# A change to a kernel

A Trainium2 kernel in raw Bass for eight cores. Each change is traced through the code before it is run; then its result is given, and at the end why.

## The inputs

From the reference program:

~~~python
kernel_name = 'mk_sandwich_d1_jaxref_1024_9a4362'
~~~

The reference program's inputs, by name, type and shape, before any split over the cores:

~~~text
L0_attn_x: float32 [8, 4096, 1024]
L0_attn_W_qkv: float32 [1024, 3072]
L0_attn_W_o: float32 [1024, 1024]
L0_ffn_w1: float32 [4096, 1024]
L0_ffn_b1: float32 [4096]
L0_ffn_w2: float32 [1024, 4096]
L0_ffn_b2: float32 [1024]
L0_ffn_gamma: float32 [1024]
L0_ffn_beta: float32 [1024]
~~~

## The kernel

This version passes the check below. Parts that the changes do not touch are left out, as marked.

~~~python
import numpy as np
import contextlib
import itertools
import concourse.bass as bass
import concourse.mybir as mybir
# ... lines 6 to 17 stand in the diff
NWP = 32
NX = 5
def build(NT=4096):
    T = NT // 128
    assert T == 32
    nc = bass.Bass("TRN2", target_bir_lowering=False)
# ... lines 24 to 37 stand in the diff
    base = (nc.sbuf_base - SB_BYTES + 31) // 32 * 32
    def at(name, off, shape, dt):
        return nc.alloc_sbuf_tensor_at(name, [128] + shape, dt, offset=base + off).ap()
    O_WQKV = 0
    O_WO = O_WQKV + 49152
    O_W1 = O_WO + 16384
    O_W2 = O_W1 + 32768
    O_X = O_W2 + 32768
    O_LT = O_X + NX * 4096
    O_WQT = O_LT + 4096
    O_KSQ = O_WQT + 3072
    O_H1F = O_KSQ + 4096
    O_KT = O_H1F + 8192
# ... lines 51 to 62 left out
    assert O_ST + 1792 <= SB_BYTES
    wq = at("wq", O_WQKV, [8, 1024], BF16)
# ... lines 65 to 79 stand in the diff
    vt = at("vt", O_V, [1024], BF16)
    yf = at("yf", O_Y, [8, 128], BF16)
    sbd = at("sbd", O_SBD, [8, 128], BF16)
    scT = at("scT", O_SC, [2, 8, 128], BF16)
    ksq = at("ksq", O_KSQ, [1024], F32)
    junk = at("junk", O_SC, [512], BF16)
# ... lines 86 to 93 stand in the diff
    st = at("st", O_ST, [448], F32)
    iid = at("iid", O_KSQ, [128], I32)
# ... lines 96 to 117 stand in the diff
    khs, ksd, rk = cols(16), cols(16), cols(16)
    kcm = cols(32)
    nmo = cols(8)
    acc1, acc2, tot = cols(NWP), cols(NWP), cols(2)
    wraw = cols(2)
    wm, wms, th, nth = cols(2), cols(2), cols(2), cols(2)
    am1, dq1, s1, ss1 = cols(1), cols(4), cols(1), cols(4)
    amq, am2, dq2, s2 = cols(4), cols(1), cols(2), cols(1)
    bn5, mv5, sd5, r5, nb5 = cols(12), cols(4), cols(2), cols(2), cols(2)
    def c1(ap, i):
        return ap[:, i:i + 1]
    PP = [es.enter_context(nc.psum_tensor(f"pp{i}", [128, 1024], F32)) for i in range(3)]
    PZ = es.enter_context(nc.psum_tensor("pz", [128, 1024], F32))
    PM = PZ[:, 0:512]
    PT = PM.bitcast(BF16)
    PSS = PZ[:, 512:1024]
    slots = itertools.count()
    slot = {}
    for key in (("K", 0), ("V", 0), ("K", 1), ("Q", 0, 0), ("Q", 0, 1)):
# ... lines 137 to 173 left out
    def half(n, h):
        return PP[n % 3][:, h * 512:(h + 1) * 512]
    def sem(name):
        return es.enter_context(nc.semaphore(name))
    s_fr = [sem(f"pair_emptied{i}") for i in range(3)]
    def emptied(n, h=1):
        return 2 * (n // 3) + 1 + h
    def before(n, h=1):
        return 2 * (n // 3) - 1 + h
    s_xld = [sem(f"x_loaded{i}") for i in range(NX)]
    s_xst = [sem(f"x1_stored{i}") for i in range(NX)]
    s_ost = [sem(f"out_stored{i}") for i in range(NX)]
    s_kld = [sem(f"wk_loaded{i}") for i in range(8)]
    s_old = [sem(f"wo_loaded{i}") for i in range(8)]
    s_qld, s_vld = sem("wq_loaded"), sem("wv_loaded")
    s_kc, s_osum, s_oc = sem("wk_centred"), sem("wo_summed"), sem("wo_centred")
    s_b1 = [sem(f"b1_loaded{i}") for i in range(2)]
    s_seed = sem("b1_in_psum")
    s_cst, s_iota, s_S0 = sem("constants"), sem("iota"), sem("state_zero")
# ... lines 193 to 200 stand in the diff
    s_S = sem("state_out")
    s_wld = [sem(f"piece_loaded{i}") for i in range(12)]
    s_abs, s_absv, s_lt, s_q = sem("piece_summed"), sem("piece_summed_v"), sem("piece_lt"), sem("piece_quantized")
# ... lines 204 to 213 stand in the diff
    quants_in = [0] * 8 + [2, 3] * 4 + [3, 4] * 6 + [2]
    sums = iter([("sum", k, j) for k in range(2) for j in range(NWP)])
    quantizations = iter([("quant", k, j) for k in range(2) for j in range(NWP)])
    plan = []
    for t in range(T):
        a = list(itertools.islice(sums, sums_in[t] if t < len(sums_in) else 0))
        b = list(itertools.islice(quantizations, quants_in[t] if t < len(quants_in) else 0))
        plan.append([p for both in itertools.zip_longest(a, b) for p in both if p])
    last_sum = [max(i for i in range(T) if ("sum", k, NWP - 1) in plan[i]) for k in range(2)]
    assert all(p[0] == "sum" or last_sum[p[1]] + 3 <= i for i in range(T) for p in plan[i])
    pieces = [p for row in plan for p in row]
    assert len(pieces) == 4 * NWP
    place = {p: q for q, p in enumerate(pieces)}
    by_scalar = [0 if t == 0 else 1 if t % 2 == 0 else 4 for t in range(T)]
    by_vector = {p for t, row in enumerate(plan)
                 for p in [x for x in row if x[0] == "sum"][by_scalar[t]:]}
    nsum = [sum(1 for p in pieces[:q] if p[0] == "sum" and (p in by_vector) == (r in by_vector))
            for q, r in enumerate(pieces)]
    nqua = [sum(1 for p in pieces[:q] if p[0] == "quant") for q in range(len(pieces))]
# ... lines 233 to 239 stand in the diff
        if t + 1 < T:
            turns.append(("K", t + 1))
        if t + 3 < T and on_pe(t + 3):
# ... lines 243 to 249 stand in the diff
        return (pc[:, b] if b < 4 else pc2[:, b - 4]), s_wld[b]
    def piece_landed(q):
# ... lines 252 to 274 stand in the diff
        def proj_q(u):
            for g in range(2):
                n = nQ(u, g)
                PE.wait_ge(s_fr[n % 3], before(n))
# ... lines 279 to 288 stand in the diff
        def h1_ready(u):
# ... lines 290 to 296 stand in the diff
                PE.wait_ge(s_tout, turn_no["H", f])
            for j in range(8):
                mi = PE.transpose(PT[:, j * 128:(j + 1) * 128],
                                  h1t[:, j * 128:(j + 1) * 128], ident[:])
            mi.then_inc(s_turn, 1)
        def turn_k(u):
# ... lines 303 to 305 left out
            for j in range(8):
                mi = PE.transpose(PT[:, j * 128:(j + 1) * 128],
                                  kt[:, u % 2, j * 128:(j + 1) * 128], ident[:])
            mi.then_inc(s_turn, 1)
# ... lines 310 to 314 left out
        def scores(t, g):
            n = nSC(t, g)
            PE.wait_ge(s_fr[n % 3], before(n))
            for h in range(8 * g, 8 * g + 8):
                par, j = h % 2, h // 2
                a = par * 512 + (j - 4 * g) * 128
                mi = PE.matmul(pair(n)[:, a:a + 128],
# ... lines 322 to 325 left out
            mi.then_inc(s_sc, 1)
        def attend(t):
# ... lines 328 to 338 left out
            for g in range(2):
                PE.wait_ge(s_fr[nSC(t, g) % 3], emptied(nSC(t, g)))
                for h in range(8 * g, 8 * g + 8):
                    par, j = h % 2, h // 2
                    mi = PE.matmul(pair(n)[par * 64:par * 64 + 64, j * 128:(j + 1) * 128],
# ... lines 344 to 346 left out
                mi.then_inc(s_Y, 1)
        def state(t):
            for h in range(16):
                par, j = h % 2, h // 2
                mi = PE.matmul(PSS[par * 64:par * 64 + 64, j * 64:(j + 1) * 64],
# ... lines 352 to 355 left out
            mi.then_inc(s_upd, 1)
        def out_proj(t):
            n = nWO(t)
            PE.wait_ge(s_fr[nY(t) % 3], emptied(nY(t)))
            for h in range(2):
                PE.wait_ge(s_fr[n % 3], before(n, h))
                for kk in range(8):
                    if t == 0 and h == 0:
                        PE.wait_ge(s_oc, kk + 1)
                    mi = PE.matmul(half(n, h), lhsT=yf[:, kk, :],
                                   rhs=wo[:, kk, h * 512:(h + 1) * 512],
                                   start=(kk == 0), stop=(kk == 7))
                mi.then_inc(s_wo, 1)
# ... lines 369 to 383 stand in the diff
            for h in range(2):
                if t >= 1:
# ... lines 386 to 394 stand in the diff
        turn_h1(0)
        turn_h1(1)
# ... lines 397 to 399 left out
        proj(0, nV(0), wv, s_V)
# ... lines 401 to 406 left out
        for t in range(T):
            u = t + 1
            if 2 <= u < T:
# ... lines 410 to 417 stand in the diff
                    mean(k)
            PE.wait_ge(s_tout, turn_no["K", t] + 1)
# ... lines 420 to 448 left out
    def dve_program(V):
        def ln1(t):
            xb = xs[:, t % NX]
            V.wait_ge(s_xld[t % NX], 16 * (t // NX + 1))
# ... lines 453 to 487 left out
        def centre_wo(kk):
            if kk < 4:
                V.wait_ge(s_old[kk], 16)
                V.tensor_reduce(out=c1(nmo, kk), in_=wost[:, kk], axis=AX.X, op=ALU.add)
                V.drain()
                V.tensor_scalar(out=c1(nmo, kk), in0=c1(nmo, kk), scalar1=-1.0 / D,
                                scalar2=None, op0=ALU.mult)
                V.drain()
            else:
                V.wait_ge(s_osum, kk - 3)
            V.tensor_scalar(out=wo[:, kk], in0=wost[:, kk], scalar1=c1(nmo, kk),
                            scalar2=None, op0=ALU.add).then_inc(s_oc, 1)
        def masks(t):
            if t >= 1:
                V.wait_ge(s_Y, 2 * t)
            for g in range(2):
                n = nSC(t, g)
                V.wait_ge(s_sc, 2 * t + g + 1)
                V.tensor_tensor(
# ... lines 507 to 509 left out
                    op=ALU.mult).then_inc(s_fr[n % 3], 2)
        def k_sums(t):
            V.wait_ge(s_ksq, t + 1)
            V.tensor_reduce(out=khs, in_=ksq[:].rearrange("p (h e) -> p h e", e=64),
                            axis=AX.X, op=ALU.add).then_inc(s_ksr, 1)
        def v_scaled(t):
# ... lines 516 to 518 left out
            V.drain()
            V.wait_ge(s_V, 2 * t + 2)
            V.tensor_tensor(out=vt[:].rearrange("p (h e) -> p h e", e=64),
                            in0=pair(n).rearrange("p (h e) -> p h e", e=64),
                            in1=rk.unsqueeze(-1).broadcast_to([128, 16, 64]),
                            op=ALU.mult).then_inc(s_fr[n % 3], 2)
        def quant_piece(p):
# ... lines 526 to 537 stand in the diff
            q = place[p]
            buf, s_ld = piece_buf(q)
            V.wait_ge(s_ld, piece_landed(q))
            V.tensor_reduce(out=c1((acc1, acc2)[p[1]], p[2]), in_=buf, axis=AX.X, op=ALU.add,
                            apply_absolute_value=True).then_inc(s_absv, 1)
        def w_total(k):
            for s_done, mine in ((s_abs, False), (s_absv, True)):
                V.wait_ge(s_done, sum(1 for p in pieces if p[0] == "sum" and p[1] <= k
                                      and (p in by_vector) == mine))
            V.tensor_reduce(out=c1(tot, k), in_=(acc1, acc2)[k], axis=AX.X,
                            op=ALU.add).then_inc(s_tot, 1)
        def w_threshold(k):
# ... lines 550 to 552 left out
            V.drain()
# ... lines 554 to 559 left out
            V.drain().then_inc(s_th, 1)
        def front_a(t):
            V.wait_ge(s_xld[(T + t) % NX], 16 * ((T + t) // NX + 1))
# ... lines 563 to 565 left out
            V.scalar_tensor_tensor(out=h4[:], in0=xs[:, (T + t) % NX], scalar=c1(mv3, 2 * t),
                                   in1=gam[:], op0=ALU.subtract, op1=ALU.mult)
            V.drain()
# ... lines 569 to 575 stand in the diff
            V.drain()
            V.tensor_scalar(out=am1, in0=am1, scalar1=EPS, scalar2=None, op0=ALU.max)
            V.drain()
            V.reciprocal(out=s1, in_=am1)
            V.tensor_scalar(out=c1(dq1, t % 4), in0=am1, scalar1=c1(wms, 0), scalar2=None,
                            op0=ALU.mult)
            V.drain()
            V.tensor_scalar(out=s1, in0=s1, scalar1=127.0, scalar2=None, op0=ALU.mult)
            V.reciprocal(out=c1(ss1, t % 4), in_=c1(dq1, t % 4))
# ... lines 585 to 596 stand in the diff
            V.tensor_reduce(out=c1(amq, s), in_=gsb[:, s * 1024:(s + 1) * 1024], axis=AX.X,
                            op=ALU.max, apply_absolute_value=True)
        def quant2(t):
            V.drain()
            V.tensor_reduce(out=am2, in_=amq, axis=AX.X, op=ALU.max)
            V.drain()
            V.tensor_scalar(out=am2, in0=am2, scalar1=EPS, scalar2=None, op0=ALU.max)
            V.drain()
            V.reciprocal(out=s2, in_=am2)
            V.tensor_scalar(out=c1(dq2, t % 2), in0=am2, scalar1=c1(wms, 1), scalar2=None,
# ... lines 607 to 622 stand in the diff
                V.wait_ge(s_gbl[2], 16)
            for h in range(2):
                hh = slice(h * 512, (h + 1) * 512)
                V.wait_ge(s_f2, 2 * t + h + 1)
                V.scalar_tensor_tensor(out=z[:, hh], in0=PZ[:, hh], scalar=c1(dq2, t % 2),
                                       in1=b2b[:, hh], op0=ALU.mult,
                                       op1=ALU.add).then_inc(s_z, 1)
                if h == 0 and 3 <= t + 3 < T:
                    ln3(t + 3, True)
            V.drain()
            for h in range(2):
                V.bn_stats(out=bn5[:, 6 * h:6 * h + 6], in_=z[:, h * 512:(h + 1) * 512])
            V.drain()
            V.bn_aggr(out=mv5[:, 2 * (t % 2):2 * (t % 2) + 2], in_=bn5[:]).then_inc(s_bn5, 1)
        def ln5_r(t):
# ... lines 638 to 640 left out
            V.drain()
            V.tensor_scalar(out=c1(nb5, p), in0=c1(mv5, 2 * p), scalar1=c1(r5, p),
                            scalar2=-1.0, op0=ALU.mult, op1=ALU.mult).then_inc(s_r5, 1)
        def final(t):
            V.wait_ge(s_zn, t + 1)
            V.tensor_tensor(out=xs[:, (T + t) % NX], in0=zb[:, t % 2], in1=xs[:, (T + t) % NX],
# ... lines 647 to 652 stand in the diff
        V.tensor_scalar(out=mask[:], in0=iid[:], scalar1=0, scalar2=None, op0=ALU.is_ge)
        V.tensor_scalar(out=ident[:], in0=iid[:], scalar1=0, scalar2=None, op0=ALU.is_equal)
        V.drain().then_inc(s_cst, 1)
# ... lines 656 to 659 left out
        for kk in range(8):
# ... lines 661 to 664 left out
            V.drain()
            V.tensor_scalar(out=km, in0=km, scalar1=1.0 / 64, scalar2=None, op0=ALU.mult)
            V.drain()
            V.tensor_tensor(out=wk[:, kk].rearrange("p (h e) -> p h e", e=64),
                            in0=kst[:, kk].rearrange("p (h e) -> p h e", e=64),
                            in1=km.unsqueeze(-1).broadcast_to([128, 16, 64]),
                            op=ALU.subtract).then_inc(s_kc, 1)
# ... lines 672 to 674 left out
        ln1_r(2)
# ... lines 676 to 681 stand in the diff
                x1(t - 1)
# ... lines 683 to 711 left out
            for p in mine[ahead:]:
                if p[0] == "quant":
# ... lines 714 to 719 stand in the diff
            if t == T - 1:
# ... lines 721 to 748 left out
    def act_program(A):
        def ln1_sd(t):
            p = t % 2
            A.wait_ge(s_bn1, t + 1)
            A.activation(out=c1(sd1, p), in_=c1(mv1, 2 * p + 1), func=AF.Sqrt,
                         bias=epsv).then_inc(s_sd1, 1)
        def h1(t):
            A.wait_ge(s_r1, t + 1)
# ... lines 757 to 765 stand in the diff
            A.activation(out=junk[:], in_=half(n, 0), func=AF.Square, accum_out=c1(ssq, 0))
            A.drain()
            A.activation(out=b0, in_=c1(ssq, 0), func=AF.Identity, scale=1.0 / D, bias=epsv)
            A.wait_ge(s_wo, 2 * t + 2)
            A.activation(out=junk[:], in_=half(n, 1), func=AF.Square, accum_out=c1(ssq, 1))
            A.drain()
            A.activation(out=c1(sd2, t % 2), in_=c1(ssq, 1), func=AF.Sqrt, scale=1.0 / D,
                         bias=b0).then_inc(s_sd2, 1)
        def ln3_sd(t):
            A.wait_ge(s_bn3, t + 1)
            A.activation(out=c1(sd3, t % 2), in_=c1(mv3, 2 * t + 1), func=AF.Sqrt,
                         scale=1.0 + EPS, bias=eps2v).then_inc(s_sd3, 1)
        def k_out(t):
# ... lines 779 to 781 left out
            for h in range(2):
                A.wait_ge(s_K, 2 * t + h + 1)
                A.copy(out=kt[:, t % 2, h * 512:(h + 1) * 512],
                       in_=half(n, h)).then_inc(s_fr[n % 3], 1)
# ... lines 786 to 791 left out
        def q_out(u, g):
            n = nQ(u, g)
            A.wait_ge(s_Q, u + g + 1)
            A.copy(out=qf[:, :, 4 * g:4 * g + 4, :],
                   in_=pair(n)[:].rearrange("p (m a n) -> p a m n", m=4, a=2)
                   ).then_inc(s_fr[n % 3], 2)
# ... lines 798 to 804 stand in the diff
                ci = A.copy(out=c1(wraw, key[1]), in_=PM[:, 0:1])
            ci.then_inc(s_tout, 1)
        def k_sd(t):
            A.wait_ge(s_ksr, t + 1)
            A.activation(out=ksd, in_=khs, func=AF.Sqrt, scale=1.0 / 64,
                         bias=epsv).then_inc(s_ksd, 1)
# ... lines 811 to 823 left out
        def piece_sum(p):
            q = place[p]
            buf, s_ld = piece_buf(q)
            A.wait_ge(s_ld, piece_landed(q))
            A.activation(out=buf, in_=buf, func=AF.Abs,
                         accum_out=c1((acc1, acc2)[p[1]], p[2])).then_inc(s_abs, 1)
        def gelu(t, s):
# ... lines 831 to 837 stand in the diff
            n = nF(t, s)
            if t == 0 and s <= 1:
                A.wait_ge(s_b1[s], 16)
            A.wait_ge(s_xq1, t + 1)
# ... lines 842 to 847 stand in the diff
            A.activation(out=c1(sd5, p), in_=c1(mv5, 2 * p + 1), func=AF.Sqrt,
                         bias=epsv).then_inc(s_sd5, 1)
        def zn(t):
            p = t % 2
            A.wait_ge(s_r5, t + 1)
            A.activation(out=zb[:, p], in_=zb[:, p], func=AF.Identity, scale=c1(r5, p),
                         bias=c1(nb5, p)).then_inc(s_zn, 1)
        def wo_sum(kk):
            A.wait_ge(s_old[kk], 16)
            A.activation(out=wojk[:], in_=wost[:, kk], func=AF.Identity,
                         scale=-1.0 / D, accum_out=c1(nmo, kk)).then_inc(s_osum, 1)
            A.drain()
# ... lines 860 to 929 left out
        gelu(0, 3)
# ... lines 931 to 936 stand in the diff
                    ln3_sd(t + 2)
# ... lines 938 to 943 left out
            if t + 1 < T:
                for s in range(1, 4):
# ... lines 946 to 958 stand in the diff
        def store_x1(t):
# ... lines 960 to 972 stand in the diff
            SP.dma_start(out=kst[:, kk],
                         in_=wqkv_h[kk * 128:(kk + 1) * 128, 1024:2048]).then_inc(s_kld[kk], 16)
        load(2)
        load(3)
# ... lines 977 to 1015 stand in the diff
                             ).then_inc(s_ost[(t - 1) % NX], 16)
                if t + 3 < T:
                    if t == 1:
                        SP.wait_ge(s_xst[(T - 1) % NX], 16 * ((T - 1) // NX + 1))
                    else:
# ... lines 1021 to 1033 stand in the diff
    def pool_program(GP):
        GP.iota(out=iid[:], pattern=[[1, 128]], base=0, channel_multiplier=-1)
        GP.drain().then_inc(s_iota, 1)
        wsrc = wqkv_h.rearrange("(c p) n -> p c n", p=128)
        GP.wait_ge(s_kld[5], 16)
        GP.dma_start(out=wv[:], in_=wsrc[:, :, 2048:3072]).then_inc(s_vld, 16)
        GP.dma_start(out=wq[:], in_=wsrc[:, :, 0:1024]).then_inc(s_qld, 16)
        for kk in range(8):
            GP.dma_start(out=wost[:, kk], in_=wo_h[kk * 128:(kk + 1) * 128, :]
                         ).then_inc(s_old[kk], 16)
        def below(p):
            q = place[p]
            j = nqua[q]
            GP.wait_ge(s_th, p[1] + 1)
            buf, s_ld = piece_buf(q)
            GP.wait_ge(s_ld, piece_landed(q))
            if j >= 2:
# ... lines 1051 to 1075 stand in the diff
                GP.wait_ge(s_K, 2 * T)
                GP.dma_start(out=b1b[:, 0:1024], in_=b1_h[:, 0:1024].partition_broadcast(128)
                             ).then_inc(s_b1[0], 16)
                GP.dma_start(out=b1b[:, 1024:HID], in_=b1_h[:, 1024:HID].partition_broadcast(128)
                             ).then_inc(s_b1[1], 16)
            GP.dma_start(out=dst[:], in_=src.partition_broadcast(128)).then_inc(s_gbl[k], 16)
# ... lines 1082 to 1088 left out
def kernel(L0_attn_x, L0_attn_W_qkv, L0_attn_W_o, L0_ffn_w1, L0_ffn_b1,
           L0_ffn_w2, L0_ffn_b2, L0_ffn_gamma, L0_ffn_beta):
# ... lines 1091 to 1102 stand in the diff
    }
    in_maps = [{"x": np.ascontiguousarray(x[b]), **common} for b in range(B)]
    res = run_bass_kernel_spmd(nc, in_maps, core_ids=list(range(B)))
    return np.stack([res.results[b]["out"] for b in range(B)], axis=0)
~~~

## The check

Each version is built for the chip and then run in the instruction-level simulator with its race detector on. The run must end, and the outputs must be finite and agree with the reference within bounds. A version can fail by a data race, a semaphore race, a deadlock, NaN or inf, wrong values, a read of memory that it has not written, or a refusal by the build. The simulator fills memory that was never written with NaN and refuses most reads of bytes that still belong to an earlier tile.

## Change 1, to the kernel above

~~~diff
--- before.py
+++ after.py
@@ -6,12 +6,14 @@
 from concourse.bass_utils import run_bass_kernel_spmd
 F32 = mybir.dt.float32
 BF16 = mybir.dt.bfloat16
+F16 = mybir.dt.float16
 FP8 = mybir.dt.float8e4
 I32 = mybir.dt.int32
 AF = mybir.ActivationFunctionType
 ALU = mybir.AluOpType
 AX = mybir.AxisListType
 M32 = 12582912.0
+M16 = 1536.0
 EPS = 1e-5
 D = 1024
 HID = 4096
@@ -24,14 +26,17 @@
     x_h = nc.dram_tensor("x", [NT, D], F32, kind="ExternalInput").ap()
     wqkv_h = nc.dram_tensor("w_qkv", [D, 3 * D], F32, kind="ExternalInput").ap()
     wo_h = nc.dram_tensor("w_o", [D, D], F32, kind="ExternalInput").ap()
-    w1_h = nc.dram_tensor("w1", [HID, D], F32, kind="ExternalInput").ap()
+    w1_h = nc.dram_tensor("w1p", [HID, D], F32, kind="ExternalInput").ap()
     b1_h = nc.dram_tensor("b1", [1, HID], F32, kind="ExternalInput").ap()
-    w2_h = nc.dram_tensor("w2", [D, HID], F32, kind="ExternalInput").ap()
+    w2_h = nc.dram_tensor("w2p", [HID, D], F32, kind="ExternalInput").ap()
     b2_h = nc.dram_tensor("b2", [1, D], F32, kind="ExternalInput").ap()
     gamma_h = nc.dram_tensor("gamma", [1, D], F32, kind="ExternalInput").ap()
     beta_h = nc.dram_tensor("beta", [1, D], F32, kind="ExternalInput").ap()
     out_h = nc.dram_tensor("out", [NT, D], F32, kind="ExternalOutput").ap()
     x1_h = nc.dram_tensor("x1s", [NT, D], F32, kind="Internal").ap()
+    h1s_h = nc.dram_tensor("h1s", [T, 128, 512], F32, kind="Internal").ap()
+    xq1s_h = nc.dram_tensor("xq1s", [T, 128, 512], F32, kind="Internal").ap()
+    xq2s_h = nc.dram_tensor("xq2s", [4 * T, 128, 512], F32, kind="Internal").ap()
     es = contextlib.ExitStack()
     SB_BYTES = 212768
     arena = es.enter_context(nc.sbuf_tensor("arena", [128, SB_BYTES // 4], F32))
@@ -65,15 +70,15 @@
     wk = at("wk", O_WQKV + 16384, [8, 1024], BF16)
     wv = at("wv", O_WQKV + 32768, [8, 1024], BF16)
     wo = at("wo", O_WO, [8, 1024], BF16)
-    w1p = at("w1p", O_W1, [4, HID], BF16)
-    w1q = w1p.bitcast(FP8).rearrange("p b (n e) -> p b n e", e=2)
-    w2p = at("w2p", O_W2, [16, D], BF16)
-    w2q = w2p.bitcast(FP8).rearrange("p b (n e) -> p b n e", e=2)
+    w1q = at("w1q", O_W1, [8, HID], FP8)
+    w2q = at("w2q", O_W2, [32, D], FP8)
     kst = at("kst", O_W1, [8, 1024], F32)
     wost = at("wost", O_W2, [8, 1024], F32)
     xs = at("xs", O_X, [NX, 1024], F32)
     h1t = at("h1t", O_H1T, [1024], BF16)
-    h1f = at("h1f", O_H1F, [4, 8, 128], BF16)
+    h1f = at("h1f", O_H1F, [4, 1024], BF16)
+    h1f_w = h1f.bitcast(F32)
+    h1t_w = h1t.bitcast(F32)
     kt = at("kt", O_KT, [2, 1024], BF16)
     kf = at("kf", O_KF, [8, 128], BF16)
     qf = at("qf", O_QF, [2, 8, 128], BF16)
@@ -86,8 +91,7 @@
     pc = at("pc", O_PC, [4, 1024], F32)
     pc2 = at("pc2", O_W2, [8, 1024], F32)
     lt = at("lt", O_LT, [2, 1024], BF16)
-    wqtp = at("wqtp", O_WQT, [3, 512], BF16)
-    wqt = wqtp.bitcast(FP8).rearrange("p i (n e) -> p i n e", e=2)
+    blk = at("blk", O_WQT, [512], F32)
     mask = at("mask", O_MASK, [128], BF16)
     ident = at("ident", O_IDENT, [128], BF16)
     ones = at("ones", O_ONES, [128], F32)
@@ -96,22 +100,27 @@
     wojk = at("wojk", O_LT, [1024], BF16)
     gsb = at("gsb", O_WQKV, [4096], F32)
     b1b = at("b1b", O_WQKV + 16384, [HID], F32)
-    xq2f = at("xq2f", O_WQKV + 32768, [2, 32, 128], BF16)
-    xq2t = at("xq2t", O_WO, [4096], BF16)
+    xq2f = at("xq2f", O_WQKV + 32768, [2, 4, 1024], BF16)
+    xq2f_w = xq2f.bitcast(F32)
+    xq2t = at("xq2t", O_WO, [4, 1024], BF16)
+    xq2r, xq2t_w = xq2t.bitcast(F16), xq2t.bitcast(F32)
+    blk2 = at("blk2", O_KT, [4, 512], F32)
     zb = at("zb", O_WO + 8192, [2, 1024], F32)
     gam = at("gam", O_PC, [1024], F32)
     bet = at("bet", O_PC + 4096, [1024], F32)
     b2b = at("b2b", O_PC + 8192, [1024], F32)
     h4 = at("h4", O_PC + 12288, [1024], F32)
-    xq1t = [at("xq1t0", O_LT, [1024], BF16), at("xq1t1", O_KSQ, [1024], BF16)]
-    xq1f = [at("xq1f0", O_WQT, [8, 128], BF16), at("xq1f1", O_H1F, [8, 128], BF16)]
+    xq1t = at("xq1t", O_LT, [1024], BF16)
+    xq1t_w = xq1t.bitcast(F32)
+    xq1f = [at("xq1f0", O_LT + 2048, [1024], BF16), at("xq1f1", O_H1F, [1024], BF16)]
+    xq1f_w = [x.bitcast(F32) for x in xq1f]
     _sc = [0]
     def cols(n):
         a = _sc[0]
         _sc[0] += n
         assert _sc[0] <= 448
         return st[:, a:a + n]
-    epsv, eps2v = cols(1), cols(1)
+    epsv, eps2v, m16v = cols(1), cols(1), cols(1)
     bn1, mv1, sd1, r1, nb1 = cols(12), cols(4), cols(2), cols(2), cols(2)
     ssq, b0, sd2, r2 = cols(2), cols(1), cols(2), cols(1)
     bn3, mv3, sd3, c3 = cols(12), cols(2 * T), cols(2), cols(T)
@@ -193,8 +202,8 @@
     s_bn1, s_sd1, s_r1, s_h1 = sem("ln1_stats"), sem("ln1_sd"), sem("ln1_r"), sem("h1")
     s_sd2, s_bn3, s_sd3 = sem("ln2_sd"), sem("ln3_stats"), sem("ln3_sd")
     s_ksq, s_ksr, s_ksd = sem("k_squares"), sem("k_sums"), sem("k_sd")
-    s_h1tp = [sem(f"h1_transposed{i}") for i in range(2)]
-    s_wtp = [sem(f"piece_transposed{i}") for i in range(3)]
+    s_h1x, s_blk = sem("h1_blocks"), sem("blocks_stored")
+    s_h1ld = [sem(f"h1_loaded{i}") for i in range(2)]
     s_turn, s_tout = sem("pe_turned"), sem("turned_out")
     s_K, s_Q, s_V = sem("pe_k"), sem("pe_q"), sem("pe_v")
     s_sc, s_Y, s_upd, s_wo = sem("pe_scores"), sem("pe_y"), sem("pe_state"), sem("pe_wo")
@@ -204,10 +213,11 @@
     s_tot, s_th = sem("w_total"), sem("w_threshold")
     s_gbl = [sem(f"affine_loaded{i}") for i in range(3)]
     s_xq1 = sem("xq1")
-    s_xq1tp = [sem(f"xq1_transposed{i}") for i in range(2)]
+    s_xq1ld = [sem(f"xq1_loaded{i}") for i in range(2)]
     s_f1, s_f2 = sem("pe_ffn1"), sem("pe_ffn2")
-    s_xq2 = sem("xq2")
-    s_xq2tp = [sem(f"xq2_transposed{i}") for i in range(4)]
+    s_s2, s_rnd, s_xq2 = sem("quant_scale2"), sem("xq2_rounded"), sem("xq2_blocks")
+    s_xq2st = [sem(f"xq2_stored{i}") for i in range(4)]
+    s_xq2ld = [sem(f"xq2_loaded{i}") for i in range(4)]
     s_z, s_bn5, s_sd5, s_r5, s_zn, s_out = (sem("z_out"), sem("ln5_stats"), sem("ln5_sd"),
                                             sem("ln5_r"), sem("zn"), sem("out_ready"))
     sums_in = [4, 7, 4, 8, 4, 8, 4, 5] + [2, 3] * 4
@@ -233,7 +243,17 @@
     def quants(t):
         return [p for p in plan[t] if p[0] == "quant"] if 0 <= t < T else []
     def on_pe(f):
-        return f < 4 or (f % 2 == 1 and f <= last_sum[1] + 3)
+        return f < 4
+    def chunk(tile, kk):
+        return tile.rearrange("p (n m e) -> p n m e", m=4, e=2)[:, :, kk // 2, kk % 2]
+    def blocks(tile):
+        return tile.rearrange("p (a m i) -> p a m i", a=4, m=4)
+    def turned(tile):
+        return tile.rearrange("p (a j m) -> p a m j", a=4, m=4)
+    def h1_chunk(u, kk):
+        if on_pe(u):
+            return h1f[:, u % 4, kk * 128:(kk + 1) * 128]
+        return chunk(h1f[:, u % 4], kk)
     turns = [("H", 0), ("H", 1), ("K", 0), ("H", 2)]
     for t in range(T):
         turns += [("mean", k) for k in range(2) if t == last_sum[k] + 2]
@@ -243,7 +263,10 @@
             turns.append(("H", t + 3))
     turn_no = {key: e for e, key in enumerate(turns)}
     def h1_landed(f):
-        return 16 * sum(1 for g in range(f + 1) if g % 2 == f % 2 and not on_pe(g))
+        return 64 * sum(1 for g in range(f + 1) if g % 2 == f % 2 and not on_pe(g))
+    nblk = sum(1 for f in range(T) if not on_pe(f))
+    def h1_blocks(f):
+        return sum(1 for g in range(f + 1) if not on_pe(g))
     early = 3 * NWP
     def piece_buf(q):
         b = q % 12 if q < early else q % 4
@@ -252,23 +275,25 @@
         return 16 * (q // 12 + 1 if q < early else early // 12 + (q - early) // 4 + 1)
     def buf_before(q):
         return q - 12 if q < early else q - 12 if q < early + 4 else q - 4
+    behind = {}
+    for q in range(12, len(pieces)):
+        behind[buf_before(q)] = q
     def piece_src(p):
         j = p[2]
-        if p[1] == 0:
-            return w1_h[j * 128:(j + 1) * 128, :]
-        return (w2_h[(j // 4) * 128:(j // 4 + 1) * 128, :]
-                .rearrange("p (e b n) -> p e b n", e=2, b=4)[:, :, j % 4, :])
+        return (w1_h, w2_h)[p[1]][j * 128:(j + 1) * 128, :]
+    def piece_dst(p):
+        j = p[2]
+        return w1q[:, j // 4, (j % 4) * 1024:(j % 4 + 1) * 1024] if p[1] == 0 else w2q[:, j]
     es.enter_context(nc.Block())
     def pe_program(PE):
         def proj(u, n, w, sem_done, halves=(0, 1)):
-            hf = h1f[:, u % 4]
             for h in halves:
                 if before(n, h) > 0:
                     PE.wait_ge(s_fr[n % 3], before(n, h))
                 for kk in range(8):
                     if u == 0 and w is wk and h == 0:
                         PE.wait_ge(s_kc, kk + 1)
-                    mi = PE.matmul(half(n, h), lhsT=hf[:, kk, :],
+                    mi = PE.matmul(half(n, h), lhsT=h1_chunk(u, kk),
                                    rhs=w[:, kk, h * 512:(h + 1) * 512],
                                    start=(kk == 0), stop=(kk == 7))
                 mi.then_inc(sem_done, 1)
@@ -279,10 +304,16 @@
                 for m in range(4):
                     f0 = (4 * g + m) * 128
                     for kk in range(8):
+                        two = h1f[:, u % 4:u % 4 + 2]
+                        if on_pe(u):
+                            rhs = two[:, :, kk * 128:(kk + 1) * 128]
+                        else:
+                            rhs = two.rearrange("p t (n m e) -> p t n m e", m=4,
+                                                e=2)[:, :, :, kk // 2, kk % 2]
                         mi = PE.matmul(pair(n)[:, m * 256:(m + 1) * 256]
                                        .rearrange("p (a n) -> p a n", a=2),
                                        lhsT=wq[:, kk, f0:f0 + 128],
-                                       rhs=h1f[:, u % 4:u % 4 + 2, kk, :],
+                                       rhs=rhs,
                                        start=(kk == 0), stop=(kk == 7),
                                        skip_group_check=True)
                 mi.then_inc(s_Q, 1)
@@ -290,7 +321,7 @@
             if on_pe(u):
                 PE.wait_ge(s_tout, turn_no["H", u] + 1)
             else:
-                PE.wait_ge(s_h1tp[u % 2], h1_landed(u))
+                PE.wait_ge(s_h1ld[u % 2], h1_landed(u))
         def turn_h1(f):
             PE.wait_ge(s_h1, f + 1)
             if turn_no["H", f] > 0:
@@ -369,15 +400,15 @@
         def ffn1(t, slabs):
             xf = xq1f[t % 2]
             if 0 in slabs:
-                PE.wait_ge(s_xq1tp[t % 2], 16 * (t // 2 + 1))
+                PE.wait_ge(s_xq1ld[t % 2], 64 * (t // 2 + 1))
             for s in slabs:
                 n = nF(t, s)
                 PE.wait_ge(s_seed, 4 * t + s + 1)
                 for h in range(2):
                     c0 = (2 * s + h) * 512
                     for kk in range(8):
-                        mi = PE.matmul(half(n, h), lhsT=xf[:, kk, :],
-                                       rhs=w1q[:, kk % 4, c0:c0 + 512, kk // 4],
+                        mi = PE.matmul(half(n, h), lhsT=chunk(xf, kk),
+                                       rhs=w1q[:, kk, c0:c0 + 512],
                                        start=False, stop=(kk == 7), skip_group_check=True)
                 mi.then_inc(s_f1, 1)
         def ffn2(t):
@@ -386,9 +417,10 @@
                     PE.wait_ge(s_z, 2 * (t - 1) + h + 1)
                 for kk in range(32):
                     if h == 0 and kk % 8 == 0:
-                        PE.wait_ge(s_xq2tp[kk // 8], 16 * (t + 1))
-                    mi = PE.matmul(PZ[:, h * 512:(h + 1) * 512], lhsT=xq2f[:, t % 2, kk, :],
-                                   rhs=w2q[:, kk % 16, h * 512:(h + 1) * 512, kk // 16],
+                        PE.wait_ge(s_xq2ld[kk // 8], 64 * (t + 1))
+                    mi = PE.matmul(PZ[:, h * 512:(h + 1) * 512],
+                                   lhsT=chunk(xq2f[:, t % 2, kk // 8], kk % 8),
+                                   rhs=w2q[:, kk, h * 512:(h + 1) * 512],
                                    start=(kk == 0), stop=(kk == 31))
                 mi.then_inc(s_f2, 1)
         PE.wait_ge(s_cst, 2)
@@ -410,8 +442,7 @@
                 h1_ready(u)
                 proj(u, nK(u), wk, s_K)
             if u == T:
-                for k in range(3):
-                    PE.wait_ge(s_wtp[k], 16 * len(range(k, 2 * NWP, 3)))
+                PE.wait_ge(s_q, 2 * NWP)
                 ffn1(0, [0])
             for k in range(2):
                 if t == last_sum[k] + 2:
@@ -526,12 +557,8 @@
             q = place[p]
             j = nqua[q]
             V.wait_ge(s_lt, j + 1)
-            if j >= 3:
-                V.wait_ge(s_wtp[j % 3], 16 * (j // 3))
-            V.scalar_tensor_tensor(out=wqt[:, j % 3].rearrange("p n e -> p e n"),
-                                   in0=piece_buf(q)[0].rearrange("p (e n) -> p e n", e=2),
-                                   scalar=c1(th, p[1]),
-                                   in1=lt[:, j % 2].rearrange("p (e n) -> p e n", e=2),
+            V.scalar_tensor_tensor(out=piece_dst(p), in0=piece_buf(q)[0],
+                                   scalar=c1(th, p[1]), in1=lt[:, j % 2],
                                    op0=ALU.is_gt, op1=ALU.subtract,
                                    saturate=False).then_inc(s_q, 1)
         def piece_sum_v(p):
@@ -569,7 +596,6 @@
             V.scalar_tensor_tensor(out=h4[:], in0=h4[:], scalar=c1(c3, t), in1=bet[:],
                                    op0=ALU.mult, op1=ALU.add)
         def front_b(t):
-            p = t % 2
             V.drain()
             V.tensor_reduce(out=am1, in_=h4[:], axis=AX.X, op=ALU.max,
                             apply_absolute_value=True)
@@ -585,12 +611,12 @@
             V.drain()
             V.tensor_scalar(out=h4[:], in0=h4[:], scalar1=s1, scalar2=M32,
                             op0=ALU.mult, op1=ALU.add)
-            if t >= 2:
-                V.wait_ge(s_xq1tp[p], 16 * (t // 2))
-            V.drain()
-            V.tensor_scalar(out=xq1t[p][:, 0:1024], in0=h4[:], scalar1=M32, scalar2=None,
+            V.drain()
+            V.tensor_scalar(out=xq1t[:], in0=h4[:], scalar1=M32, scalar2=None,
                             op0=ALU.subtract)
-            V.drain().then_inc(s_xq1, 1)
+            V.drain()
+            V.wait_ge(s_blk, 16 * (nblk + t))
+            V.transpose(out=turned(blk), in_=blocks(xq1t_w)).then_inc(s_xq1, 1)
         def absmax(t, s):
             n = nF(t, s)
             V.wait_ge(s_fr[n % 3], emptied(n))
@@ -607,16 +633,15 @@
                             op0=ALU.mult)
             V.drain()
             V.tensor_scalar(out=s2, in0=s2, scalar1=127.0, scalar2=None, op0=ALU.mult)
-            V.drain()
+            V.drain().then_inc(s_s2, 1)
             for s in range(4):
-                g = gsb[:, s * 1024:(s + 1) * 1024]
-                V.tensor_scalar(out=g, in0=g, scalar1=s2, scalar2=M32, op0=ALU.mult,
-                                op1=ALU.add)
+                V.wait_ge(s_rnd, 4 * t + s + 1)
+                V.tensor_scalar(out=xq2t[:, s], in0=xq2r[:, s], scalar1=M16, scalar2=None,
+                                op0=ALU.subtract)
                 V.drain()
                 if t >= 1:
-                    V.wait_ge(s_xq2tp[s], 16 * t)
-                V.tensor_scalar(out=xq2t[:, s * 1024:(s + 1) * 1024], in0=g, scalar1=M32,
-                                scalar2=None, op0=ALU.subtract).then_inc(s_xq2, 1)
+                    V.wait_ge(s_xq2st[s], 16 * t)
+                V.transpose(out=turned(blk2[:, s]), in_=blocks(xq2t_w[:, s])).then_inc(s_xq2, 1)
         def z_stats(t):
             z = zb[:, t % 2]
             if t == 0:
@@ -647,6 +672,7 @@
                             op=ALU.add).then_inc(s_out, 1)
         V.memset(epsv, EPS)
         V.memset(eps2v, EPS * EPS)
+        V.memset(m16v, M16)
         V.memset(ones[:], 1.0)
         V.drain().then_inc(s_cst, 1)
         V.wait_ge(s_iota, 1)
@@ -676,6 +702,11 @@
         V.memset(sbd[:], 0.0).then_inc(s_S0, 1)
         for kk in range(4):
             centre_wo(kk)
+        def turn_h1(f):
+            V.wait_ge(s_h1, f + 1)
+            if h1_blocks(f) > 1:
+                V.wait_ge(s_blk, 16 * (h1_blocks(f) - 1))
+            V.transpose(out=turned(blk), in_=blocks(h1t_w)).then_inc(s_h1x, 1)
         for t in range(T + 1):
             u, f = t + 1, t + 3
             if t >= 1:
@@ -714,6 +745,8 @@
                     quant_piece(p)
                 else:
                     piece_sum_v(p)
+            if f < T and not on_pe(f):
+                turn_h1(f)
             if t == T - 3:
                 front_a(0)
                 front_b(0)
@@ -757,9 +790,19 @@
             if t >= 1 and on_pe(t - 1):
                 A.wait_ge(s_turn, turn_no["H", t - 1] + 1)
             elif t >= 1:
-                A.wait_ge(s_h1tp[(t - 1) % 2], h1_landed(t - 1))
-            A.activation(out=h1t[:], in_=xs[:, t % NX], func=AF.Identity,
-                         scale=c1(r1, t % 2), bias=c1(nb1, t % 2)).then_inc(s_h1, 1)
+                A.wait_ge(s_h1x, h1_blocks(t - 1))
+            if on_pe(t):
+                for e in range(2):
+                    hi = A.activation(out=h1t.rearrange("p (m e a i) -> p e m a i", m=4, e=2,
+                                                        a=4)[:, e],
+                                      in_=xs[:, t % NX].rearrange("p (a m i e) -> p e m a i",
+                                                                  a=4, m=4, e=2)[:, e],
+                                      func=AF.Identity, scale=c1(r1, t % 2),
+                                      bias=c1(nb1, t % 2))
+            else:
+                hi = A.activation(out=h1t[:], in_=xs[:, t % NX], func=AF.Identity,
+                                  scale=c1(r1, t % 2), bias=c1(nb1, t % 2))
+            hi.then_inc(s_h1, 1)
         def ln2_sd(t):
             n = nWO(t)
             A.wait_ge(s_wo, 2 * t + 1)
@@ -798,7 +841,7 @@
         def turned_out(key):
             A.wait_ge(s_turn, turn_no[key] + 1)
             if key[0] == "H":
-                ci = A.copy(out=h1f[:, key[1] % 4], in_=PT.rearrange("p (j n) -> p j n", n=128))
+                ci = A.copy(out=h1f[:, key[1] % 4], in_=PT)
             elif key[0] == "K":
                 ci = A.copy(out=kf[:], in_=PT.rearrange("p (j n) -> p j n", n=128))
             else:
@@ -831,7 +874,7 @@
             n = nF(t, s)
             A.wait_ge(s_f1, 4 * t + s + 1)
             if t >= 1:
-                A.wait_ge(s_xq2, 4 * (t - 1) + s + 1)
+                A.wait_ge(s_rnd, 4 * (t - 1) + s + 1)
             A.activation(out=gsb[:, s * 1024:(s + 1) * 1024], in_=pair(n)[:], func=AF.Gelu,
                          scale=c1(dq1, t % 4)).then_inc(s_fr[n % 3], 2)
         def seed(t, s):
@@ -842,6 +885,13 @@
             A.wait_ge(s_fr[n % 3], before(n))
             A.activation(out=pair(n)[:], in_=b1b[:, s * 1024:(s + 1) * 1024],
                          func=AF.Identity, scale=c1(ss1, t % 4)).then_inc(s_seed, 1)
+        def round2(t):
+            A.wait_ge(s_s2, t + 1)
+            for s in range(4):
+                if t >= 1:
+                    A.wait_ge(s_xq2, 4 * (t - 1) + s + 1)
+                A.activation(out=xq2r[:, s], in_=gsb[:, s * 1024:(s + 1) * 1024],
+                             func=AF.Identity, scale=s2, bias=m16v).then_inc(s_rnd, 1)
         def ln5_sd(t):
             p = t % 2
             A.wait_ge(s_bn5, t + 1)
@@ -931,6 +981,7 @@
         seed(1, 1)
         ln2_sd(T - 1)
         seed(1, 2)
+        round2(0)
         for t in range(T + 1):
             if t >= 1:
                 if t + 2 < T:
@@ -946,13 +997,43 @@
                     gelu(t + 1, s)
                     if t + 2 < T:
                         seed(t + 2, s - 1)
+                round2(t + 1)
     def sp_program(SP):
         def rows(ap, t):
             return ap[t * 128:(t + 1) * 128, :]
-        def turn_xq1(t):
+        def fetch(dst, src, s_ld):
+            for q in range(4):
+                SP.dma_start(out=dst[:, q * 128:(q + 1) * 128],
+                             in_=src[q * 32:(q + 1) * 32].rearrange("i (a n) -> a i n", a=4)
+                             ).then_inc(s_ld, 16)
+        def store_xq1(t):
             SP.wait_ge(s_xq1, t + 1)
-            SP.dma_start_transpose(out=xq1f[t % 2], in_=xq1t[t % 2]
-                                   ).then_inc(s_xq1tp[t % 2], 16)
+            SP.dma_start(out=xq1s_h[t], in_=blk[:]).then_inc(s_blk, 16)
+        def fetch_xq1(t):
+            SP.wait_ge(s_blk, 16 * (nblk + t + 1))
+            fetch(xq1f_w[t % 2], xq1s_h[t], s_xq1ld[t % 2])
+        def store_h1(f):
+            SP.wait_ge(s_h1x, h1_blocks(f))
+            SP.dma_start(out=h1s_h[f], in_=blk[:]).then_inc(s_blk, 16)
+        def fetch_h1(f):
+            SP.wait_ge(s_blk, 16 * h1_blocks(f))
+            SP.wait_ge(s_V, 2 * (f - 3))
+            SP.wait_ge(s_Q, 2 * ((f - 4) // 2 + 1))
+            fetch(h1f_w[:, f % 4], h1s_h[f], s_h1ld[f % 2])
+        def store_xq2(t, s):
+            SP.wait_ge(s_xq2, 4 * t + s + 1)
+            SP.dma_start(out=xq2s_h[4 * t + s], in_=blk2[:, s]).then_inc(s_xq2st[s], 16)
+        def fetch_xq2(t, s):
+            SP.wait_ge(s_xq2st[s], 16 * (t + 1))
+            if t >= 2:
+                SP.wait_ge(s_f2, 2 * (t - 1))
+            fetch(xq2f_w[:, t % 2, s], xq2s_h[4 * t + s], s_xq2ld[s])
+        def turn_xq2(t):
+            for s in range(4):
+                store_xq2(t, s)
+                if s >= 1:
+                    fetch_xq2(t, s - 1)
+            fetch_xq2(t, 3)
         def load(x):
             SP.dma_start(out=xs[:, x % NX], in_=rows(x_h, x) if x < T else rows(x1_h, x - T)
                          ).then_inc(s_xld[x % NX], 16)
@@ -960,13 +1041,18 @@
             n = nWO(t)
             SP.wait_ge(s_fr[n % 3], emptied(n))
             SP.dma_start(out=rows(x1_h, t), in_=xs[:, t % NX]).then_inc(s_xst[t % NX], 16)
-        def turn_quant(p):
-            j = nqua[place[p]]
-            SP.wait_ge(s_q, j + 1)
-            c, b = p[2] // 4, p[2] % 4
-            dst = (w1p[:, :, p[2] * 128:(p[2] + 1) * 128] if p[1] == 0 else
-                   w2p[:, 4 * b:4 * b + 4, c * 128:(c + 1) * 128])
-            SP.dma_start_transpose(out=dst, in_=wqtp[:, j % 3]).then_inc(s_wtp[j % 3], 16)
+        def load_piece(q):
+            dst, s_ld = piece_buf(q)
+            SP.dma_start(out=dst, in_=piece_src(pieces[q])).then_inc(s_ld, 16)
+        def load_behind_sum(p):
+            o = place[p]
+            if o in behind:
+                SP.wait_ge(s_absv if p in by_vector else s_abs, nsum[o] + 1)
+                load_piece(behind[o])
+        def load_behind_quant(p):
+            if place[p] in behind:
+                SP.wait_ge(s_q, nqua[place[p]] + 1)
+                load_piece(behind[place[p]])
         load(0)
         load(1)
         for kk in range(8):
@@ -977,39 +1063,42 @@
         for t in range(T):
             f = t + 3
             if t >= 1:
+                if f - 1 < T and not on_pe(f - 1):
+                    store_h1(f - 1)
                 store_x1(t - 1)
-            for p in quants(t)[:1]:
-                turn_quant(p)
-            if t >= 1:
+                if t == 1:
+                    SP.wait_ge(s_oc, 8)
+                    for q in range(4, 12):
+                        load_piece(q)
+                for p in plan[t - 1]:
+                    if p[0] == "sum":
+                        load_behind_sum(p)
+                if f - 1 < T and not on_pe(f - 1):
+                    fetch_h1(f - 1)
                 SP.wait_ge(s_xst[(t - 1) % NX], 16 * ((t - 1) // NX + 1))
                 if t <= 3:
                     SP.wait_ge(s_bn3, t)
             load(t + 4)
-            if f < T and not on_pe(f):
-                SP.wait_ge(s_h1, f + 1)
-                SP.wait_ge(s_V, 2 * (f - 3))
-                SP.wait_ge(s_Q, 2 * ((f - 4) // 2 + 1))
-                SP.dma_start_transpose(out=h1f[:, f % 4], in_=h1t[:]
-                                       ).then_inc(s_h1tp[f % 2], 16)
-            for p in quants(t)[1:]:
-                turn_quant(p)
+            if t == 0:
+                SP.wait_ge(s_old[5], 16)
+                for q in range(4):
+                    load_piece(q)
+            for p in quants(t):
+                load_behind_quant(p)
             if t == T - 3:
-                for k in range(3):
-                    SP.wait_ge(s_wtp[k], 16 * len(range(k, 2 * NWP, 3)))
-                turn_xq1(0)
+                store_xq1(0)
+                fetch_xq1(0)
             if t == T - 1:
-                turn_xq1(1)
+                store_xq1(1)
+                fetch_xq1(1)
         store_x1(T - 1)
-        for s in range(4):
-            SP.wait_ge(s_xq2, s + 1)
-            SP.dma_start_transpose(out=xq2f[:, 0, 8 * s:8 * s + 8, :],
-                                   in_=xq2t[:, s * 1024:(s + 1) * 1024]
-                                   ).then_inc(s_xq2tp[s], 16)
+        turn_xq2(0)
         for t in range(T + 1):
             f, v = t + 2, t + 1
             if f < T:
+                store_xq1(f)
                 SP.wait_ge(s_f1, 4 * (f - 1))
-                turn_xq1(f)
+                fetch_xq1(f)
             if t >= 1:
                 SP.wait_ge(s_out, t)
                 SP.dma_start(out=rows(out_h, t - 1), in_=xs[:, (T + t - 1) % NX]
@@ -1021,13 +1110,7 @@
                         SP.wait_ge(s_ost[(t - 2) % NX], 16 * ((t - 2) // NX + 1))
                     load(T + t + 3)
             if v < T:
-                for s in range(4):
-                    SP.wait_ge(s_xq2, 4 * v + s + 1)
-                    if v >= 2:
-                        SP.wait_ge(s_f2, 2 * (v - 1))
-                    SP.dma_start_transpose(out=xq2f[:, v % 2, 8 * s:8 * s + 8, :],
-                                           in_=xq2t[:, s * 1024:(s + 1) * 1024]
-                                           ).then_inc(s_xq2tp[s], 16)
+                turn_xq2(v)
         for i in range(NX):
             SP.wait_ge(s_ost[i], 16 * len(range(i, T, NX)))
             SP.wait_ge(s_xst[i], 16 * len(range(i, T, NX)))
@@ -1051,25 +1134,9 @@
                 GP.wait_ge(s_q, j - 1)
             GP.tensor_scalar(out=lt[:, j % 2], in0=buf, scalar1=c1(nth, p[1]),
                              scalar2=None, op0=ALU.is_lt).then_inc(s_lt, 1)
-        for q, p in enumerate(pieces):
-            if q == 4:
-                GP.wait_ge(s_oc, 8)
-            if q >= 3 and pieces[q - 3][0] == "quant":
-                below(pieces[q - 3])
-            if q >= 12:
-                o = buf_before(q)
-                if pieces[o][0] == "sum":
-                    GP.wait_ge(s_absv if pieces[o] in by_vector else s_abs, nsum[o] + 1)
-                else:
-                    GP.wait_ge(s_q, nqua[o] + 1)
-            dst, s_ld = piece_buf(q)
-            if p[1] == 1:
-                dst = dst.rearrange("p (e n) -> p e n", e=2)
-            if q >= 3:
-                GP.wait_ge(piece_buf(q - 3)[1], piece_landed(q - 3))
-            GP.dma_start(out=dst, in_=piece_src(p)).then_inc(s_ld, 16)
-        for p in pieces[-3:]:
-            below(p)
+        for p in pieces:
+            if p[0] == "quant":
+                below(p)
         GP.wait_ge(s_q, 2 * NWP)
         for k, (dst, src) in enumerate(((gam, gamma_h), (bet, beta_h), (b2b, b2_h))):
             if k == 2:
@@ -1091,12 +1158,18 @@
     x = np.ascontiguousarray(np.asarray(L0_attn_x, dtype=np.float32))
     B, L, Dm = x.shape
     nc = build(NT=L)
+    w_qkv = np.asarray(L0_attn_W_qkv, dtype=np.float32)
+    w1 = np.asarray(L0_ffn_w1, dtype=np.float32)
+    w2 = np.asarray(L0_ffn_w2, dtype=np.float32)
+    w1p = w1.T.reshape(4, 4, 32, 2, 4, 1024).transpose(1, 3, 4, 0, 2, 5)
+    w2p = w2.T.reshape(4, 4, 4, 32, 2, 1024).transpose(0, 2, 4, 1, 3, 5)
     common = {
-        "w_qkv": np.ascontiguousarray(L0_attn_W_qkv, dtype=np.float32),
+        "w_qkv": np.ascontiguousarray(w_qkv.reshape(4, 4, 32, 2, 3 * D)
+                                      .transpose(1, 3, 0, 2, 4)).reshape(D, 3 * D),
         "w_o": np.ascontiguousarray(L0_attn_W_o, dtype=np.float32),
-        "w1": np.ascontiguousarray(L0_ffn_w1, dtype=np.float32),
+        "w1p": np.ascontiguousarray(w1p).reshape(HID, D),
         "b1": np.ascontiguousarray(L0_ffn_b1, dtype=np.float32).reshape(1, -1),
-        "w2": np.ascontiguousarray(L0_ffn_w2, dtype=np.float32),
+        "w2p": np.ascontiguousarray(w2p).reshape(HID, D),
         "b2": np.ascontiguousarray(L0_ffn_b2, dtype=np.float32).reshape(1, -1),
         "gamma": np.ascontiguousarray(L0_ffn_gamma, dtype=np.float32).reshape(1, -1),
         "beta": np.ascontiguousarray(L0_ffn_beta, dtype=np.float32).reshape(1, -1),
~~~

### Trace

1. Hunks in order.
 - `M16`, F16, `m16v`: rounding constant and one more column.
 - `w1p`/`w2p` host layouts; DRAM scratch `h1s`, `xq1s`, `xq2s`.
 - `w1q`/`w2q` become plain FP8 tiles, `h1f` is `[4,1024]`, and word views are added. `blk` sits at O_WQT, `blk2` at O_KT, one `xq1t` at O_LT, `xq1f[0]` at O_LT+2048.
 - Semaphores: `s_h1x`, `s_blk`, `s_h1ld`, `s_xq1ld`, `s_s2`, `s_rnd`, `s_xq2st`, `s_xq2ld`.
 - `on_pe` is now `f < 4`; `chunk`, `blocks`, `turned`, `behind`, `piece_dst`.
 - PE: operands through `chunk`, counts of 64, wait on `s_q`.
 - DVE: quantizes straight into the weights, transposes 32×32 blocks; ACT: `round2` and the split `h1`.
 - SP: stores, fetches and piece loads; Pool: `below`, no longer the piece loads.
 - Host: permuted weights.

2. Layout. Does the DVE path agree with the weights? `blocks(h1t_w)` gives word a*128+m*32+i, holding features a*256+m*64+2i+e. In quadrant q the block transpose puts token j into partition 32q+i, and `turned(blk)` puts it at word a*128+j*4+m. `fetch` takes rows 32q..32q+31 as `"i (a n) -> a i n"` into columns q*128 onward, so partition a*32+i holds word q*128+j*4+m. `chunk` reads (n, m, e) with n=32q+j, kk=2m+e. The row for chunk kk, partition a*32+i, is feature a*256+m*64+2i+e. The host's `reshape(4,4,32,2,..).transpose(1,3,0,2,4)` is (m,e,a,i): the same feature.

3. The PE path for tiles 0..3: ACT writes `(m e a i)` from `(a m i e)`, two activations with three free dims each. Transposing 128 columns at kk*128 gives partition a*32+i, the same feature. Pairs for `proj_q` start at u=0, 2, 4, ..., so a pair never mixes the two layouts; 3 is `on_pe` with 2, and 4 goes with 5.

4. FFN weights. `w1p` row order is (m,e,c,a,i), so piece j=kk*4+c goes to `w1q[:, j // 4, (j % 4) * 1024...]`: right. `w2p` is (s,m,e,a,i), so j=8s+kk goes to `w2q[:, j]`, read with `xq2f[:, t % 2, kk // 8]` and `kk % 8`: right. The tile sizes are 32768 bytes each, as before.

5. Bits. Does a pair of bf16 moved as fp32 survive? A word with a zero high half is an fp32 subnormal. The Trainium skill's page on DVE scalar operands and raw-bit mode treats subnormals as preserved through fp32 ADD, and a transpose performs no arithmetic here. Finite bf16 high halves make no NaN word. The suspicion finds no support.

6. `blk` is a single buffer. `turn_h1(4)`: `h1_blocks`=1, no wait. `turn_h1(5)` waits 16, set by the store of tile 4. Last, `turn_h1(31)` waits 16*27. `nblk`=28, so `front_b(0)` waits 448, all h1 stores; `front_b(1)` waits 464. SP `store_h1(31)` is at t=29 ahead of `store_xq1(0)` in that trip, so no cycle. `fetch` waits for the full store count before reading DRAM.

7. `h1f` slot reuse: `fetch_h1(f)` waits `s_V` ≥ 2(f-3), which is V through tile f-4, and `s_Q` of the pair with f-4; f=4 gives 2 and 2. Sharing of `s_h1ld[f%2]`: could tile f+2's increments meet tile f's wait? The fetch of f+2 follows `store_x1(f-1)`, hence PE's `out_proj(f-1)`. The loop has `h1_ready(u)` for u=f near the top of trip f-1. The wait is past.

8. Timing of fetches: SP trip t fetches tile t+2, after `store_x1(t-1)` and the sums of `plan[t-1]`. PE trip t needs t+1, plus t+2 for a pair starting at u=t+1. Neither needs work that lies after that fetch. The `proj_q` call site is left out.

9. Piece loads. Sums number 64 over t=0..15, quants 64 over t=8..28. Pieces 0..3 load at SP trip 0, 4..11 at trip 1 after `s_oc` ≥ 8, so `pc2` does not cover live `wost`. A sum in `plan[t-1]` releases its buffer at trip t; row sizes reach 8, so q-12 is never in q's own row. Index 84 starts row 16; rows 16..19 hold 84–86, 87–90, 91–93, 94–97. Pieces 96 and 97 sit behind 84 and 85, released at trip 16. Later q-4 lies in the preceding row, since no row exceeds four. No cycle appears.

10. Overlay of `w2q` with `pc2`: the first 96 pieces are all sums and the 32 quants of k=0. The quants of k=1 write `w2q` afterwards on the same DVE queue with drains between, and each k=0 quant waited `s_lt`, so Pool's reads are over too. PE waits `s_q` ≥ 64 before `ffn1(0,[0])`, which covers both weights.

11. O_LT: the quants end in row 28; `front_b(0)` is at t=29 on the same engine with drains, and `xq1f[0]` is fetched only after `s_xq1`. `xq1f[1]` covers slot 0, last tile 28; its fetch at T-1 follows `front_b(1)`.

12. `round2`: s2*g+1536 lies in 1409..1663, where fp16 spacing is 1, so it rounds to an integer; bf16 holds it after the subtraction. DVE waits `s_rnd` 4t+s+1, subtracts in place at the same two-byte positions, drains, then transposes. ACT's next `round2` waits `s_xq2` for that slab, `gelu` waits `s_rnd`, and `s2` is not rewritten before all four `s_rnd`. `blk2` reuse waits `s_xq2st[s]` ≥ 16*t.

13. First use of `xq2t` over `wo` and `blk2` over `kt`: ACT runs `ln2_sd(T - 1)`, which waits `s_wo`, before `round2(0)`. MATMULs complete in order per the Trainium skill's TensorE page, so reads issued earlier are over. The extents after O_KT are left out.

14. `s_xq2ld[s]`: could fetch t+1 meet the wait for t? The earlier code held DVE on the transpose itself; now it is held on the store only. `store_xq2(t+1)` needs `quant2(t+1)`, hence all slabs of `ffn1(t+1)`. Whether PE or DVE passes `ffn2(t)` first stands in left-out tail lines. Likewise whether `ln5_r(t)` stands before `quant2(t+1)` on DVE against ACT's `round2(t+1)`. The printed lines establish neither a race nor a cycle.

15. Legality: `fetch` pairs a `[128,128]` destination with a `[4,32,128]` source of equal size; SBUF partitions come from dim 0, as the DMA page demands. The Trainium skill does not say whether the builder accepts unequal ranks. The `chunk` operands step 8 elements inside a row, legal for FP8/bf16 matmul. Columns add to about 345 from the printed lists, under 448.

16. Weighing: no printed line gives a failure. The riskiest new access is the shared `blk`, closed by `V.wait_ge(s_blk, 16 * (nblk + t))` and its h1 counterpart; the tail order of step 14 leaves the remaining doubt. The forecast is a pass.

Verdict before the run: it passes the check (chance of passing: 72 in 100).

### Result

The version failed with a semaphore race.

~~~text
SemaphoreRace: SP (I-16789) increments semaphore 202:xq2_loaded0 from 64 to 80 and is not ordered after PE (I-5563)'s wait for it >= 64, which can be met by SP (I-16753) (incremented it to 16), SP (I-16754) (incremented it to 32), SP (I-16755) (incremented it to 48), SP (I-16756) (incremented it to 64) and also by SP (I-16754) (incremented it to 32), SP (I-16755) (incremented it to 48), SP (I-16756) (incremented it to 64) and this update: on hardware the wait may pass after either.
~~~

## Trying a fix

SP increments 202:xq2_loaded0 to 16, 32, 48 and 64 by I-16753 to I-16756, the four DMAs of `fetch_xq2(0, 0)`. I-16789 (64 to 80) is the first DMA of `fetch_xq2(1, 0)`. PE I-5563 is `ffn2(0)`'s wait for 64. Step 14 asked this question and left it open. The change holds DVE on `s_xq2st`, so for the detector nothing orders the next fetch after the earlier increments or PE's wait; `s_f2` ≥ 2(t-1) covers only tile t-2. All four slabs and every t from 1 share the slip. A repair can order the fetch after the wait or after its counted increments. SP waiting for 64*t does the latter, without making SP depend on further PE work. The printed `s_h1ld` and `s_xq1ld` fetches already follow PE work.

~~~diff
--- before.py
+++ after.py
@@ -1026,4 +1026,6 @@
         def fetch_xq2(t, s):
             SP.wait_ge(s_xq2st[s], 16 * (t + 1))
+            if t >= 1:
+                SP.wait_ge(s_xq2ld[s], 64 * t)
             if t >= 2:
                 SP.wait_ge(s_f2, 2 * (t - 1))
~~~

Each fetch adds 4*16 = 64, so before tile t slab `s` stands at 64*t. The next increments then come after all those PE's wait counts. The new wait depends only on DMAs SP already issued, so it can close no cycle, and it takes no space. The remaining doubt is a second fault hidden behind the first: the tail order in left-out lines, or wrong values from the new layouts. A pass is likely. Chance of passing: 80 in 100.

The patched version passed the check.

The run confirms that waiting for `64 * t` on `s_xq2ld[s]` removes the race and closes no cycle in the simulator; the patched version was not run on a chip. This cures the fault for all slabs and keeps the change. That the `s_h1ld` fetches "already follow PE work" rests partly on the left-out call of `out_proj`; no other printed place needs mending.

## Why change 1 failed

An increment that a wait did not count is safe if ordered after the wait or after the increments it counted. Before the change, `V.wait_ge(s_xq2tp[s], 16 * t)` supplied the second order. The Trainium skill's DMA page warns that DMAs in flight on one semaphore can fill each other's count. This was not run on a chip.

The trace in hindsight. Step 14 went wrong. It asked the right question, "could fetch t+1 meet the wait for t?", and saw that DVE is "held on the store only", but then set it aside because the order of `ffn2(t)` stands in unprinted lines. It followed only the `s_xq2` guard, back to `quant2(t+1)` and `ffn1(t+1)`, and did not list the other printed guards of `fetch_xq2(t+1, s)`. `s_f2` reaches `ffn2(t-1)`; `SP.wait_ge(s_out, t)` reaches the output of tile t-1; `s_f1` and `s_xq2` reach `ffn1` and the quantizing. None names `ffn2(t)`.

It also did not ask whether the earlier fetch had landed. That order needs no knowledge of PE's tail, and the patched version supplies it on SP alone. With neither order in the printed lines, 72 was too high.

Step 16 then ranked `blk` as the riskiest access, although its reuse is guarded by store counts.

Step 9 has a slip without effect: it puts q-4 always in the preceding row. Piece 101 starts row 21, and piece 97, behind which it loads, is in row 19, two rows back. That only lets its buffer be released earlier.

To carry over. When a wait for a load's completion is replaced by one for an earlier store, check whether the load's next increment of the same semaphore is still ordered after the earlier load's increments or after the consumer's wait. A guard on the buffer two tiles back does not protect a semaphore shared by consecutive tiles.
